# A change to a kernel

A Trainium2 kernel in Tile for eight cores. Each change is traced through the code before it is run; then its result is given, and at the end why.

## The inputs

From the reference program:

~~~python
kernel_name = 'mk_sandwich_d1_jaxref_r8_333c8b'
~~~

The reference program's inputs, by name, type and shape, before any split over the cores:

~~~text
L0_attn_hidden_states: bfloat16 [2, 1024, 512]
L0_attn_Wq: bfloat16 [512, 4096]
L0_attn_Wk: bfloat16 [512, 1024]
L0_attn_Wv: bfloat16 [512, 1024]
L0_attn_Wo: bfloat16 [4096, 512]
L0_ffn_w1: bfloat16 [1376, 512]
L0_ffn_w2: bfloat16 [1376, 512]
L0_ffn_w3: bfloat16 [512, 1376]
~~~

## The kernel

This version passes the check below.

~~~python
import math
import numpy as np
import ml_dtypes
from concourse import mybir, bass
from concourse.kernels.custom_comms.mesh import tile_mesh_allgather_device, tile_mesh_alltoall_device
F32 = mybir.dt.float32
BF = mybir.dt.bfloat16
FP16 = mybir.dt.float16
I16 = mybir.dt.int16
AF = mybir.ActivationFunctionType
OP = mybir.AluOpType
AX = mybir.AxisListType
GROUPS = [list(range(8))]
NT = 1024
CODE = [-1.0, -0.6961928009986877, -0.5250730514526367, -0.39491748809814453, -0.28444138169288635,
        -0.18477343022823334, -0.09105003625154495, 0.0, 0.07958029955625534, 0.16093020141124725,
        0.24611230194568634, 0.33791524171829224, 0.44070982933044434, 0.5626170039176941,
        0.7229568362236023, 1.0]
SCALE = 1.0 / math.sqrt(128.0)
EPS = 1e-5
def input_shard_spec():
    g = ("core_b", "hbm")
    all8 = ("core_a", "core_b", "hbm")
    return {
        "L0_attn_hidden_states": ("core_a", None, None),
        "L0_attn_Wq": (None, g),
        "L0_attn_Wk": (None, g),
        "L0_attn_Wv": (None, g),
        "L0_attn_Wo": (g, None),
        "L0_ffn_w1": (all8, None),
        "L0_ffn_w2": (all8, None),
        "L0_ffn_w3": (all8, None),
    }
def _tables():
    bf = ml_dtypes.bfloat16
    half = np.arange(64, dtype=np.float32)
    inv = 1.0 / 10000.0 ** (2.0 * half / 128)
    fr = np.arange(NT, dtype=np.float32)[None, :] * np.concatenate([inv, inv])[:, None]
    cos = np.cos(fr)
    sin = np.sin(fr)
    sin[64:] *= -1.0
    cs = np.stack([cos, sin], axis=1).reshape(128, 2, 2, 512).transpose(0, 2, 1, 3).reshape(128, 2048)
    p = np.arange(128)[:, None]
    a = np.arange(64)[None, :]
    band = ((p >= a) & (p <= a + 64)).astype(np.float32)
    mk = np.concatenate([band, band], axis=1)
    mk0 = np.concatenate([band * (p >= 64), band], axis=1)
    causal = (p <= np.arange(128)[None, :]).astype(np.float32)
    small = np.concatenate([np.eye(128, dtype=np.float32), mk, causal, (1.0 - mk) * -1e30, (1.0 - mk0) * -1e30], axis=1)
    sel = np.zeros((8, 16, 4, 2, 4, 16), np.float32)
    for r in range(8):
        for c in range(4):
            sel[r, :, c, r // 4, c, :] = np.eye(16)
    return small.astype(bf), cs.astype(bf), sel.reshape(128, 512).astype(bf)
class K:
    def t(self, tag, bufs, dt=BF, n=512):
        return self.w2.tile([128, n], dt, name=tag, bufs=bufs)
    def n(self, shape, dt):
        t = self.w2.tile([128, 2112], BF, name="n4", bufs=3)
        m = 1
        for v in shape[1:]:
            m *= v
        v = t[:].bitcast(dt)[0:shape[0], 0:m]
        if len(shape) == 3:
            v = v.rearrange("p (a b) -> p a b", a=shape[1])
        elif len(shape) == 4:
            v = v.rearrange("p (a b c) -> p a b c", a=shape[1], b=shape[2])
        return v
    def tr(self):
        return self.ps.tile([128, 1024], BF, name="tr", bufs=1)
    def zz(self):
        return self.ps.tile([128, 512], F32, name="zz", bufs=1)
PIECES = [(0, 4), (4, 4)]
def kernel(tc, ins, outs):
    nc = tc.nc
    k = K()
    with (
        nc.allow_low_precision("bf16 operands"),
        tc.sbuf_pool(name="const", bufs=1) as cp,
        tc.sbuf_pool(name="big", bufs=1) as big,
        tc.sbuf_pool(name="w2", bufs=2) as w2,
        tc.sbuf_pool(name="w3", bufs=3) as w3,
        tc.psum_pool(name="ps", bufs=1) as ps,
    ):
        nc.scalar.preload_act_table_set("natural_log_exp_and_others")
        k.cp, k.big, k.w2, k.w3, k.ps = cp, big, w2, w3, ps
        setup(tc, k, ins, outs)
        run(tc, k, False)
        flag = nc.values_load(k.bad[0:1, 0:1], min_val=0, max_val=128)
        with tc.If(flag > 0):
            nc.scalar.preload_act_table_set("natural_log_exp_and_others")
            load_x(nc, k)
            run(tc, k, True)
def setup(tc, k, ins, outs):
    nc = tc.nc
    cp, big = k.cp, k.big
    k.out = outs[0][:, :, :]
    k.x = ins["L0_attn_hidden_states"][:, :, :]
    small, cs, sel = _tables()
    t_small = nc.inline_tensor(small, name="tabsmall")
    t_cs = nc.inline_tensor(cs, name="tabcs")
    t_sel = nc.inline_tensor(sel, name="tabsel")
    k.sel = cp.tile([128, 512], BF, name="sel")
    tab = cp.tile([128, 640], BF, name="tab")
    k.wkv = cp.tile([128, 4, 512], BF, name="wkv")
    k.wq = cp.tile([128, 4, 1024], BF, name="wq")
    k.wo = cp.tile([128, 8, 512], BF, name="wo")
    k.tcs = [cp.tile([128, 2, 512], BF, name="tcs%d" % i) for i in range(2)]
    k.x0 = [k.w2.tile([128, 4, 512], BF, name="x4", bufs=2) for _ in range(2)]
    k.xr = cp.tile([128, len(PIECES), 512], BF, name="xr")
    xv = k.x.rearrange("b (c p) d -> b c p d", p=128)
    wq = ins["L0_attn_Wq"][:, :].rearrange("(k p) n -> p k n", p=128)
    k.xsrc = xv[0:1]
    def ldx(c, n=1):
        nc.sync.dma_start(out=k.x0[c // 4][:, c % 4:c % 4 + n, :],
                          in_=xv[0:1, c:c + n, :, :].rearrange("o c p d -> p (o c) d"))
    nc.scalar.dma_start(out=tab[:], in_=t_small[:, :])
    ldx(0)
    ldx(1)
    ldx(2, 2)
    nc.sync.dma_start(out=k.wkv[:, :, 0:256], in_=ins["L0_attn_Wk"][:, :].rearrange("(k p) n -> p k n", p=128))
    tv = t_cs[:, :].rearrange("p (h t f) -> p h t f", h=2, t=2)
    nc.sync.dma_start(out=k.tcs[0][:], in_=tv[:, 0])
    nc.sync.dma_start(out=k.wkv[:, :, 256:512], in_=ins["L0_attn_Wv"][:, :].rearrange("(k p) n -> p k n", p=128))
    nc.sync.dma_start(out=k.wq[:, :, 0:512], in_=wq[:, :, 0:512])
    k.nq = nf4_load(tc, k, ins)
    ldx(4, 4)
    nc.sync.dma_start(out=k.wq[:, :, 512:1024], in_=wq[:, :, 512:1024])
    nc.sync.dma_start(out=k.tcs[1][:], in_=tv[:, 1])
    nc.sync.dma_start(out=k.wo[:], in_=ins["L0_attn_Wo"][:, :].rearrange("(h p) n -> p h n", p=128))
    nc.sync.dma_start(out=k.sel[:], in_=t_sel[:, :])
    k.cos = [t[:, 0, :] for t in k.tcs]
    k.sin = [t[:, 1, :] for t in k.tcs]
    k.id = tab[:, 0:128]
    k.id16 = cp.tile([128, 128], FP16, name="id16")
    nc.vector.tensor_copy(k.id16[:], k.id)
    def band(i, bl=0):
        return tab[:, i * 128 + bl * 64:i * 128 + bl * 64 + 64].unsqueeze(1).to_broadcast([128, 4, 64])
    k.mk = tab[:, 128:192].unsqueeze(1).to_broadcast([128, 8, 64])
    k.nb, k.nb0 = [band(3)] * 2, [band(4), band(4, 1)]
    k.causal = cp.tile([128, 512], BF, name="causal")
    for bl in range(2):
        nc.gpsimd.tensor_copy(k.causal[:, bl * 256:(bl + 1) * 256].rearrange("p (h q) -> p h q", q=64), band(2, bl))
    k.causal = k.causal[:]
    k.reset = cp.tile([128, 512], BF, name="reset")
    nc.gpsimd.memset(k.reset[:], 1.0)
    nc.gpsimd.memset(k.reset[:].rearrange("p (c t) -> p c t", t=128)[:, :, 0:1], 0.0)
    k.reset = k.reset[:]
    k.eps = cp.tile([128, 1], F32, name="eps")[:]
    nc.vector.memset(k.eps, EPS)
    k.mhalf = cp.tile([128, 1], F32, name="mhalf")[:]
    nc.gpsimd.memset(k.mhalf, -0.5)
    k.ones2 = cp.tile([128, 1], BF, name="ones2")
    k.ones1 = cp.tile([128, 1], BF, name="ones1")
    nc.vector.memset(k.ones2[:], 2.0)
    nc.vector.memset(k.ones1[:], 1.0)
    warm_pe(nc, k, 13)
def warm_pe(nc, k, n, rhs=None):
    pt = k.zz()
    for _ in range(n):
        nc.tensor.matmul(pt[:], k.reset[:, 0:128], k.reset if rhs is None else rhs, start=True, stop=True)
NFW = 2112
NFN = 88064
def nf4_slot(k, i, dt=BF):
    v = k.dq[:].rearrange("p r f -> p (r f)")[:, i * NFW:(i + 1) * NFW]
    return v if dt == BF else v.bitcast(dt)
def nf4_load(tc, k, ins):
    nc = tc.nc
    k.dq = k.big.tile([128, 8, 2080], BF, name="dqall")
    q = nf4_slot(k, 0)
    nc.gpsimd.memset(q[:, 2048:NFW], 0.0)
    f1 = ins["L0_ffn_w1"][:, :].flatten()
    f2 = ins["L0_ffn_w2"][:, :].flatten()
    f3 = ins["L0_ffn_w3"][:, :].flatten()
    nc.sync.dma_start(out=q[0:43, 0:2048], in_=f1.rearrange("(p f) -> p f", f=2048))
    nc.sync.dma_start(out=q[43:86, 0:2048], in_=f2.rearrange("(p f) -> p f", f=2048))
    nc.sync.dma_start(out=q[86:128, 0:2048], in_=f3[0:42 * 2048].rearrange("(p f) -> p f", f=2048))
    nc.sync.dma_start(out=q[0:32, 2048:NFW], in_=f3[42 * 2048:NFN].rearrange("(p f) -> p f", f=64))
    return q
def nf4_steps(tc, k):
    nc = tc.nc
    big, w2 = k.big, k.w2
    W, N, NB = NFW, NFN, 33
    q = k.nq
    q3 = q.rearrange("p (b s) -> p b s", s=64)
    am = big.tile([128, NB], F32, name="nfam")
    for b0, b1 in ((0, 11), (11, 22), (22, NB)):
        nc.vector.tensor_reduce(out=am[:, b0:b1], in_=q3[:, b0:b1], axis=AX.X, op=OP.max, apply_absolute_value=True)
        yield
    rec = big.tile([128, NB], F32, name="nfrec")
    nc.vector.scalar_tensor_tensor(out=rec[:], in0=am[:], scalar=0.0, in1=am[:], op0=OP.is_equal, op1=OP.add)
    nc.vector.reciprocal(rec[:], rec[:])
    nc.vector.tensor_scalar(rec[:], rec[:], 32000.0, None, OP.mult)
    n16 = nf4_slot(k, 1, I16)
    n3 = n16.rearrange("p (b s) -> p b s", s=64)
    for b0, b1 in ((0, 11), (11, 22), (22, NB)):
        nc.vector.tensor_tensor(out=n3[:, b0:b1], in0=q3[:, b0:b1],
                                in1=rec[:, b0:b1].unsqueeze(2).to_broadcast([128, b1 - b0, 64]), op=OP.mult)
        yield
    c16 = [float(np.float16(c)) for c in CODE]
    ring = nf4_slot(k, 2, FP16)[:, 0:2048].rearrange("p (s f) -> p s f", s=4)
    dq = q
    turn = 0
    for c0 in range(0, W, 512):
        n = min(512, W - c0)
        pt = psum(k, "og", 1)[:, 0:n]
        for i in range(1, 16):
            bound = float((np.float32(CODE[i - 1]) + np.float32(CODE[i])) * np.float32(0.5)) * 32000.0
            if i >= 8:
                op, d = OP.is_gt, c16[i] - c16[i - 1]
            else:
                op, d = OP.is_le, c16[i - 1] - c16[i]
            t = ring[:, turn % 4, 0:n]
            turn += 1
            nc.vector.tensor_scalar(t, n16[:, c0:c0 + n], bound, d, op, OP.mult)
            nc.tensor.matmul(pt, k.id16[:], t, start=(i == 1), stop=(i == 15))
            if i % 5 == 0 and i < 15:
                yield
        nb = n // 64
        nc.vector.tensor_tensor(out=dq[:, c0:c0 + n].rearrange("p (b s) -> p b s", s=64),
                                in0=pt.rearrange("p (b s) -> p b s", s=64),
                                in1=am[:, c0 // 64:c0 // 64 + nb].unsqueeze(2).to_broadcast([128, nb, 64]), op=OP.mult)
        yield
    scr = nc.dram_tensor("nfscr", [3 * N], BF)[:]
    nc.sync.dma_start(out=scr[0:128 * 2048].rearrange("(p f) -> p f", f=2048), in_=dq[:, 0:2048])
    nc.sync.dma_start(out=scr[128 * 2048:3 * N].rearrange("(p f) -> p f", f=64), in_=dq[0:32, 2048:W])
    w12 = nf4_slot(k, 4)[0:86, 0:2048].rearrange("p (t f) -> p t f", t=4)
    w3n = nf4_slot(k, 5)[0:64, 0:1376]
    nc.sync.dma_start(out=w12, in_=scr[0:2 * N].rearrange("(t p f) -> p t f", p=86, f=512))
    nc.sync.dma_start(out=w3n, in_=scr[2 * N:3 * N].rearrange("(p f) -> p f", f=1376))
    k.w12, k.w3n = w12, w3n
    yield
def nf4_gather(tc, k):
    nc = tc.nc
    big = k.big
    w12, w3n = k.w12, k.w3n
    mine = k.n([128, 2080], BF)
    for w in range(2):
        pt = k.tr()[:, 0:688].rearrange("p (a b c) -> p a b c", a=4, b=2)
        for dk in range(4):
            for r in range(2):
                nc.tensor.transpose(pt[:, dk, r, :], w12[:, w * 2 + r, dk * 128:(dk + 1) * 128], k.id[0:86, 0:86])
        nc.scalar.activation(mine[:, w * 688:(w + 1) * 688], pt.rearrange("p a b c -> p (a b c)"), AF.Copy)
    pt = k.tr()[:, 0:704].rearrange("p (a b) -> p a b", a=11)
    for j in range(11):
        m = 128 if j < 10 else 96
        nc.tensor.transpose(pt[0:m, j, :], w3n[:, j * 128:j * 128 + m], k.id[0:64, 0:64])
    m3 = mine[:, 1376:2080].rearrange("p (j d) -> p j d", d=64)
    nc.scalar.activation(m3[:, 0:10, :], pt[:, 0:10, :], AF.Copy)
    nc.scalar.activation(m3[0:96, 10, :], pt[0:96, 10, :], AF.Copy)
    nc.vector.memset(m3[96:128, 10, :], 0.0)
    flat = k.dq[:].rearrange("p r f -> p (r f)")
    k.w12g = flat[:, 0:11008].rearrange("p (a h) -> p a h", a=8)
    w3g = flat[:, 11008:16640].rearrange("p (r f) -> p r f", r=8)
    k.w3g = w3g.rearrange("p r (j d) -> p r j d", d=64)
    tile_mesh_allgather_device(tc, flat[:, 0:11008].rearrange("p (a r i) -> p a r i", a=8, r=8),
                               mine[:, 0:1376].rearrange("p (a i) -> p a i", a=8), "R P a i -> S P a R i", replica_groups=GROUPS)
    tile_mesh_allgather_device(tc, w3g, mine[:, 1376:2080], "R P F -> S P R F", replica_groups=GROUPS)
def ln_stats(nc, k, src, name, pool=True):
    P = src.shape[0]
    st = k.w3.tile([128, 6], F32, name="st", bufs=5)[0:P]
    mv = k.w3.tile([128, 2], F32, name="mv", bufs=5)[0:P]
    rs = k.w3.tile([128, 1], F32, name="rs", bufs=5)[0:P]
    nc.vector.bn_stats(out=st, in_=src)
    nc.vector.bn_aggr(out=mv, in_=st)
    if pool:
        nc.vector.tensor_scalar(rs, mv[:, 1:2], EPS, None, OP.add)
        nc.gpsimd.tensor_tensor(out=rs, in0=rs, in1=k.mhalf[0:P], op=OP.pow)
    else:
        nc.scalar.activation(rs, mv[:, 1:2], AF.Ln, bias=k.eps[0:P])
        nc.scalar.activation(rs, rs, AF.Exp, scale=-0.5)
    return mv, rs
def psum(k, tag, bufs):
    return k.ps.tile([128, 512], F32, name=tag, bufs=bufs)
def tr4(k):
    return k.tr()[:, 0:512].rearrange("p (a b) -> p a b", a=4)
def sub_max(nc, k, acc, sb):
    pt = tr4(k)
    for i in range(4):
        nc.tensor.transpose(pt[:, i, :], sb[:, i * 128:(i + 1) * 128], k.id)
    nm = k.w3.tile([128, 4], BF, name="nm")
    nc.vector.tensor_reduce(out=nm[:], in_=pt, axis=AX.X, op=OP.max, negate=True)
    for i in range(4):
        nc.tensor.matmul(acc[:, i * 128:(i + 1) * 128], nm[:, i:i + 1].to_broadcast([128, 128]), k.id,
                         start=False, stop=(i == 3), skip_group_check=True)
def share_x(tc, k):
    for i, (c0, n) in enumerate(PIECES):
        recv = k.w2.tile([128, 4, 512], BF, name="rx", bufs=2)
        tile_mesh_alltoall_device(tc, recv[:], k.x0[i][:], "R (S a) c f -> S (R a) c f", replica_groups=GROUPS)
        for b in range(2):
            for c in range(n):
                p0 = (b * n + c) * 16
                tc.nc.sync.dma_start(out=k.xr[p0:p0 + 16, i, :], in_=recv[b * 64:b * 64 + 16, c, :])
def load_x(nc, k):
    k.x0 = [k.w2.tile([128, 4, 512], BF, name="x4", bufs=2) for _ in range(2)]
    for hf in range(2):
        nc.sync.dma_start(out=k.x0[hf][:], in_=k.xsrc[:, hf * 4:hf * 4 + 4].rearrange("o c p d -> p (o c) d"))
class Run:
    def __init__(self, tc, k, safe):
        self.tc, self.k, self.nc, self.safe = tc, k, tc.nc, safe
        nc = self.nc
        def bt(shape, dt, name):
            return k.big.tile(shape, dt, name=name)
        self.kr = bt([128, 2, NT + 64], BF, "kr")
        self.krp = bt([128, 2, NT + 64], BF, "krp")
        self.kt = bt([128, 2, NT], BF, "kt")
        self.ktT = bt([128, 2, 8, 128], BF, "ktT")
        self.E = {}
        self.V = bt([128, 8, 256], BF, "V")
        self.Vs = bt([128, 8, 256], BF, "Vs")
        self.gk = bt([128, 2, 8, 2], F32, "gk")
        self.av = bt([128, 2, 8], F32, "av")
        self.rk = bt([128, 2, 8], F32, "rk")
        self.rq = bt([128, 2, 2, 2, 8], F32, "rq")
        self.rs = bt([128, 8, 2, 4], F32, "rs")
        self.R = {}
        self.xnT = [None, None]
        self.q = {}
        self.oT = {}
        nc.gpsimd.memset(self.kr[:, :, 0:64], 0.0)
        nc.gpsimd.memset(self.krp[:, :, 0:64], 0.0)
        nc.gpsimd.memset(self.Vs[0:64, 0, :], 0.0)
    def norm(self, hf):
        k, nc = self.k, self.nc
        xnT = k.w2.tile([128, 4, 512], BF, name="xnT", bufs=2)
        self.xnT[hf] = xnT
        V, Vs = self.V, self.Vs
        mv4 = k.w3.tile([128, 4, 2], F32, name="mv4", bufs=2)
        rs4 = k.w3.tile([128, 4], F32, name="rs4", bufs=2)
        for cl in range(4):
            st = k.w3.tile([128, 6], F32, name="st", bufs=5)
            nc.vector.bn_stats(out=st[:], in_=k.x0[hf][:, cl, :])
            nc.vector.bn_aggr(out=mv4[:, cl, :], in_=st[:])
            if cl % 2 and (hf == 0 or cl == 3):
                a = cl - 1 if hf == 0 else 0
                nc.scalar.activation(rs4[:, a:cl + 1], mv4[:, a:cl + 1, 1], AF.Ln, bias=k.eps)
                nc.scalar.activation(rs4[:, a:cl + 1], rs4[:, a:cl + 1], AF.Exp, scale=-0.5)
        for cl in range(4):
            xn = k.t("xn", 2)
            nc.vector.tensor_scalar(xn[:], k.x0[hf][:, cl, :], mv4[:, cl, 0:1], rs4[:, cl:cl + 1], OP.subtract, OP.mult)
            if hf == 0:
                pt = psum(k, ("a", "s", "og", "os")[cl], 1)[:].bitcast(BF)[:, 0:512].rearrange("p (a b) -> p a b", a=4)
            else:
                pt = tr4(k)
            for dk in range(4):
                nc.tensor.transpose(pt[:, dk, :], xn[:, dk * 128:(dk + 1) * 128], k.id)
            if hf == 0 and cl % 2:
                nc.vector.tensor_copy(xnT[:, :, cl * 128:(cl + 1) * 128], pt)
            else:
                nc.scalar.activation(xnT[:, :, cl * 128:(cl + 1) * 128], pt, AF.Copy)
    def values(self, hf):
        k, nc = self.k, self.nc
        xnT = self.xnT[hf]
        V, Vs = self.V, self.Vs
        for cl in range(4):
            c = hf * 4 + cl
            pv = psum(k, "pj", 2)
            for dk in range(4):
                nc.tensor.matmul(pv[:, 0:256], xnT[:, dk, cl * 128:(cl + 1) * 128], k.wkv[:, dk, 256:512],
                                 start=(dk == 0), stop=(dk == 3))
            nc.scalar.activation(V[:, c, :], pv[:, 0:256], AF.Copy)
            nc.gpsimd.tensor_copy(Vs[64:128, c, :], V[0:64, c, :])
            if c < 7:
                nc.gpsimd.tensor_copy(Vs[0:64, c + 1, :], V[64:128, c, :])
    def keys(self, hf, kv):
        k, nc = self.k, self.nc
        t0 = hf * 512
        xnT, kr, krp, kt = self.xnT[hf], self.kr, self.krp, self.kt
        if kv == 0:
            self.E[hf] = k.w2.tile([128, 2, 512], BF, name="E", bufs=1)
        E = self.E[hf]
        pk = psum(k, "pj", 2)
        for dk in range(4):
            nc.tensor.matmul(pk[:], k.wkv[:, dk, kv * 128:(kv + 1) * 128], xnT[:, dk, :],
                             start=(dk == 0), stop=(dk == 3))
        kb = k.t("kb", 2)
        ek = k.t("ek", 2)
        ab = k.t("kx", 2)
        eb = k.t("f", 4, F32)
        nc.scalar.activation(ab[:], pk[:], AF.Abs)
        nc.scalar.activation(kb[:], pk[:], AF.Copy)
        nc.scalar.activation(eb[:], ab[:], AF.Exp, scale=-1.0)
        if self.safe:
            sub_max(nc, k, pk, kb)
        nc.scalar.activation(ek[:], pk[:], AF.Exp)
        nc.scalar.activation(eb[:], eb[:], AF.Ln, bias=1.0)
        nc.vector.scalar_tensor_tensor(out=eb[:], in0=kb[:], scalar=0.0, in1=eb[:], op0=OP.min, op1=OP.subtract)
        Gs = k.t("f", 4, F32)[:]
        nc.vector.tensor_tensor_scan(out=Gs, data0=k.reset, data1=eb[:], initial=0.0, op0=OP.mult, op1=OP.add)
        G3 = Gs.rearrange("p (c t) -> p c t", t=128)
        nc.vector.tensor_copy(self.gk[:, kv, hf * 4:hf * 4 + 4, :], G3[:, :, 63:128:64])
        Gc = k.t("f", 4, F32)
        nc.vector.tensor_tensor(out=Gc[:].rearrange("p (c t) -> p c t", t=128), in0=G3,
                                in1=G3[:, :, 63:64].to_broadcast([128, 4, 128]), op=OP.subtract)
        nc.scalar.activation(E[:, kv, :], Gc[:], AF.Exp, scale=1.0 / 16)
        wk = k.t("kx", 2)
        nc.scalar.activation(wk[:], Gc[:], AF.Exp, scale=-1.0 / 16)
        self.kt_done = nc.vector.tensor_tensor(out=kt[:, kv, t0:t0 + 512], in0=ek[:], in1=wk[:], op=OP.mult)
        zz = k.zz()
        for i in range(4):
            nc.tensor.matmul(zz[:, i:i + 1], ek[:, i * 128:(i + 1) * 128], k.ones1[:, 0:1], start=True, stop=True,
                             skip_group_check=True)
        nc.vector.reciprocal(self.rk[:, kv, hf * 4:hf * 4 + 4], zz[:, 0:4])
        m1 = k.t("pm", 2)
        m2 = k.t("pm", 2)
        sn = k.sin[hf]
        mul = (nc.gpsimd if hf or kv == 0 else nc.vector).tensor_tensor
        mul(out=m1[:], in0=kb[:], in1=k.cos[hf], op=OP.mult)
        mul(out=m2[0:64, :], in0=kb[64:128, :], in1=sn[64:128, :], op=OP.mult)
        mul(out=m2[64:128, :], in0=kb[0:64, :], in1=sn[0:64, :], op=OP.mult)
        krs = kr[:, kv, 64 + t0:64 + t0 + 512]
        mul(out=krs, in0=m1[:], in1=m2[:], op=OP.add)
        self.krp_done = self.kt_done
        if not self.rotated(hf, kv):
          with self.tc.issue_after(self.kt_done.ins):
            nc.vector.tensor_copy(krp[0:64, kv, 64 + t0:64 + t0 + 512], krs[64:128, :])
            self.krp_done = nc.vector.tensor_copy(krp[64:128, kv, 64 + t0:64 + t0 + 512], krs[0:64, :])
    def turn_keys(self, hf, kv):
        k, nc, kt, krp = self.k, self.nc, self.kt, self.krp
        t0 = hf * 512
        krs = self.kr[:, kv, 64 + t0:64 + t0 + 512]
        p4 = tr4(k)
        for i in range(4):
            nc.tensor.transpose(p4[:, i, :], kt[:, kv, t0 + i * 128:t0 + (i + 1) * 128], k.id)
        with self.tc.issue_after(self.krp_done.ins):
            nc.vector.tensor_tensor(out=self.ktT[:, kv, hf * 4:hf * 4 + 4, :], in0=p4,
                                    in1=self.rk[:, kv, hf * 4:hf * 4 + 4].unsqueeze(2).to_broadcast([128, 4, 128]),
                                    op=OP.mult)
    def decays(self, hf, kv):
        k, nc = self.k, self.nc
        gk = self.gk
        c0, c1 = max(hf * 4, 1), hf * 4 + 4
        d = k.w3.tile([128, 4], F32, name="dd")[:, 0:c1 - c0]
        nc.vector.tensor_tensor(out=d, in0=gk[:, kv, c0 - 1:c1 - 1, 1], in1=gk[:, kv, c0 - 1:c1 - 1, 0], op=OP.subtract)
        nc.vector.tensor_tensor(out=d, in0=d, in1=gk[:, kv, c0:c1, 0], op=OP.add)
        nc.scalar.activation(self.av[:, kv, c0:c1], d, AF.Exp, scale=1.0 / 16)
    def state(self, kv, c):
        k, nc = self.k, self.nc
        gk, av, R, V = self.gk, self.av, self.R, self.V
        if c == 0:
            return
        pu = psum(k, "pj", 2)
        nc.tensor.matmul(pu[:, 0:128], self.ktT[:, kv, c - 1, :], V[:, c - 1, kv * 128:(kv + 1) * 128],
                         start=True, stop=(c == 1))
        if c > 1:
            nc.tensor.matmul(pu[:, 0:128], k.id, R[kv, c - 1][:], start=False, stop=True)
        R[kv, c] = k.w3.tile([128, 128], BF, name="R", bufs=6)
        nc.scalar.activation(R[kv, c][:], pu[:, 0:128], AF.Copy, scale=av[:, kv, c:c + 1])
    def finish(self, late, after):
        with self.tc.issue_after(after.ins):
            for a, b in late:
                self.nc.vector.tensor_tensor(out=a, in0=a, in1=b, op=OP.add)
    def rotated(self, hf, kv):
        return hf == 1
    def queries(self, hf, kv):
        k, nc = self.k, self.nc
        t0 = hf * 512
        xnT = self.xnT[hf]
        qc = k.w2.tile([128, 2048], BF, name="qc")
        qs = k.w2.tile([128, 2048], BF, name="qs")
        qt = k.w2.tile([128, 2048], BF, name="qt")
        self.q[hf, kv] = qc, qs, qt
        def blocks(t):
            return t.rearrange("p (b q) -> p b q", q=64)
        def head(t, h):
            return t[:].rearrange("p (b h q) -> p b h q", h=4, q=64)[:, :, h, :]
        cos, sin, E = blocks(k.cos[hf]), blocks(k.sin[hf]), blocks(self.E[hf][:, kv, :])
        late = []
        for h in range(4):
            pq = psum(k, "pj", 2)
            ch = (kv * 4 + h) * 128
            for dk in range(4):
                nc.tensor.matmul(pq[:], k.wq[:, dk, ch:ch + 128], xnT[:, dk, :], start=(dk == 0), stop=(dk == 3))
            qb = k.t("qb", 4)
            nc.scalar.activation(qb[:], pq[:], AF.Copy)
            if self.safe:
                sub_max(nc, k, pq, qb)
            if h % 2 == 0:
                eq = k.t("eq", 2, n=1024)
            e = eq[:].rearrange("p (b h q) -> p b h q", h=2, q=64)[:, :, h % 2, :]
            nc.scalar.activation(e, blocks(pq[:]), AF.Exp)
            qv = blocks(qb[:])
            qch, qsh = head(qc, h), head(qs, h)
            nc.vector.tensor_tensor(out=qch, in0=qv, in1=cos, op=OP.mult)
            mul = (nc.gpsimd if (hf, kv) == (0, 1) else nc.vector).tensor_tensor
            if self.rotated(hf, kv):
                nc.gpsimd.tensor_tensor(out=qsh[0:64], in0=qv[64:128], in1=sin[64:128], op=OP.mult)
                nc.gpsimd.tensor_tensor(out=qsh[64:128], in0=qv[0:64], in1=sin[0:64], op=OP.mult)
            else:
                mul2 = (nc.gpsimd if hf == 0 and (kv == 1 or h < 3) else nc.vector).tensor_tensor
                mul2(out=qsh, in0=qv, in1=sin, op=OP.mult)
            self.last = mul(out=head(qt, h), in0=e, in1=E, op=OP.mult)
            if self.rotated(hf, kv):
                late.append((qch, qsh))
                if h >= 2:
                    with self.tc.issue_after(self.last.ins):
                        a, b = late.pop(0)
                        nc.vector.tensor_tensor(out=a, in0=a, in1=b, op=OP.add)
            if h % 2:
                zz = k.zz()
                for i in range(8):
                    nc.tensor.matmul(zz[:, i:i + 1], eq[:, i * 128:(i + 1) * 128], k.ones2[:, 0:1], start=True, stop=True,
                                     skip_group_check=True)
                nc.vector.reciprocal(self.rq[:, hf, kv, h // 2, :], zz[:, 0:8])
        return late
    def attend(self, hf, kv, cl):
        k, nc, safe = self.k, self.nc, self.safe
        kr, krp, kt, V, Vs, R = self.kr, self.krp, self.kt, self.V, self.Vs, self.R
        qc, qs, qt = self.q[hf, kv]
        if kv == 0 and cl == 0:
            self.oT[hf] = k.w2.tile([128, 8, 512], BF, name="oT", bufs=1)
        oT = self.oT[hf]
        c = hf * 4 + cl
        ck = slice(cl * 128, (cl + 1) * 128)
        vv = slice(kv * 128, (kv + 1) * 128)
        def h4(t):
            return t.rearrange("p (b h q) -> p b h q", b=2, h=4)
        psS = psum(k, "s", 1)
        biased = safe or hf == 0
        if biased:
            for bl in range(2):
                nc.tensor.matmul(psS[:, bl * 256:(bl + 1) * 256], k.id, (k.nb0 if c == 0 else k.nb)[bl],
                                 start=(bl == 0), stop=False, skip_group_check=True)
        for bl in range(2):
            w0 = c * 128 + bl * 64
            q0 = (cl * 2 + bl) * 256
            o = psS[:, bl * 256:(bl + 1) * 256]
            rot = self.rotated(hf, kv)
            nc.tensor.matmul(o, kr[:, kv, w0:w0 + 128], qc[:, q0:q0 + 256],
                             start=(not biased), stop=rot, skip_group_check=True)
            if not rot:
                nc.tensor.matmul(o, krp[:, kv, w0:w0 + 128], qs[:, q0:q0 + 256],
                                 start=False, stop=True, skip_group_check=True)
        if safe:
            sb = k.t("p", 3)
            nc.scalar.activation(sb[:], psS[:], AF.Copy)
            sub_max(nc, k, psS, sb)
        p = k.t("p", 3)
        self.last_exp = nc.scalar.activation(p[:], psS[:], AF.Exp, scale=SCALE)
        pA = psum(k, "a", 1)
        nc.tensor.matmul(pA[:], kt[:, kv, c * 128:(c + 1) * 128], qt[:, cl * 512:(cl + 1) * 512], start=True, stop=True)
        am = k.t("am", 2)
        lam = self.lam = nc.vector.scalar_tensor_tensor(out=am[:], in0=pA[:], scalar=self.rk[:, kv, c:c + 1], in1=k.causal,
                                       op0=OP.mult, op1=OP.mult)
        pm = p
        if not biased:
            pm = k.t("pm", 2)
            nc.vector.tensor_tensor(out=pm[:].rearrange("p (b q) -> p b q", q=64), in0=p[:].rearrange("p (b q) -> p b q", q=64), in1=k.mk, op=OP.mult)
        pg = psum(k, "og" if hf else "a", 1)
        for h in range(4):
            hs = slice(h * 128, (h + 1) * 128)
            nc.tensor.matmul(pg[:, hs], am[:, hs], V[:, c, vv], start=True, stop=(c == 0), skip_group_check=True)
            if c > 0:
                nc.tensor.matmul(pg[:, hs], qt[:, cl * 512 + h * 128:cl * 512 + (h + 1) * 128], R[kv, c][:], start=False, stop=True, skip_group_check=True)
        t2 = k.t("t2", 2)
        for h in range(4):
            hs = slice(h * 128, (h + 1) * 128)
            self.t2_last = nc.scalar.activation(t2[:, hs], pg[:, hs], AF.Copy, scale=self.rq[:, hf, kv, h % 2, cl * 2 + h // 2:cl * 2 + h // 2 + 1])
        zz = k.zz()
        for h in range(4):
            hs = slice(h * 128, (h + 1) * 128)
            nc.tensor.matmul(zz[:, h:h + 1], pm[:, hs], k.ones2[:, 0:1], start=True, stop=True, skip_group_check=True)
        po = psum(k, "os", 1)
        for h in range(4):
            hs = slice(h * 128, (h + 1) * 128)
            self.po_last = nc.tensor.matmul(po[:, hs], pm[:, hs], (V if h // 2 else Vs)[:, c, vv], start=True, stop=True,
                             skip_group_check=True)
        nc.vector.reciprocal(self.rs[:, c, kv, :], zz[:, 0:4])
        ob = k.t("ob", 2)
        fused = hf == 1 or kv == 1
        if not fused:
            for h in range(4):
                hs = slice(h * 128, (h + 1) * 128)
                nc.scalar.activation(ob[:, hs], po[:, hs], AF.Copy, scale=self.rs[:, c, kv, h:h + 1])
            last = lam
            nc.gpsimd.tensor_tensor(out=ob[:], in0=ob[:], in1=t2[:], op=OP.add)
        for h in range(4 if fused else 0):
            hs = slice(h * 128, (h + 1) * 128)
            last = nc.vector.scalar_tensor_tensor(out=ob[:, hs], in0=po[:, hs], scalar=self.rs[:, c, kv, h:h + 1],
                                                  in1=t2[:, hs], op0=OP.mult, op1=OP.add)
        pt = k.tr()
        for h in range(4):
            hs = slice(h * 128, (h + 1) * 128)
            nc.tensor.transpose(pt[:, hs], ob[:, hs], k.id)
        nc.scalar.activation(oT[:, kv * 4:kv * 4 + 4, ck].rearrange("p h (b q) -> p b h q", b=2), h4(pt[:, 0:512]), AF.Copy)
        return last
    def project(self, hf, cl, part, slot):
        k, nc = self.k, self.nc
        pw = psum(k, "pj", 2)
        for h in range(8):
            nc.tensor.matmul(pw[:], self.oT[hf][:, h, cl * 128:(cl + 1) * 128], k.wo[:, h, :], start=(h == 0), stop=(h == 7))
        nc.scalar.activation(part[:, slot, :], pw[:], AF.Copy)
    def exchange(self, part, n, recv=None):
        k = self.k
        if recv is None:
            recv = k.w2.tile([128, 4, 512], BF, name="rx", bufs=2)[:]
        tile_mesh_alltoall_device(self.tc, recv, part, "R (S a) c f -> S (R a) c f", replica_groups=GROUPS)
        return recv
def raise_flags(tc, k, r):
    nc = tc.nc
    m = k.t("f", 4, F32)[:, 0:144]
    nc.vector.tensor_copy(m[:, 0:16], r.rk[:].rearrange("p a b -> p (a b)"))
    nc.vector.tensor_copy(m[:, 16:80], r.rq[:].rearrange("p a b c d -> p (a b c d)"))
    nc.vector.tensor_copy(m[:, 80:144], r.rs[:].rearrange("p a b c -> p (a b c)"))
    g = k.t("f", 4, F32)[:, 0:144]
    nc.vector.tensor_scalar(g, m, 2.0 ** -50, None, OP.is_ge)
    nc.vector.tensor_scalar(m, m, 2.0 ** 50, None, OP.is_le)
    nc.vector.tensor_tensor(out=g, in0=g, in1=m, op=OP.mult)
    ok = k.w3.tile([128, 1], F32, name="fok", bufs=1)
    nc.vector.tensor_reduce(out=ok[:], in_=g, axis=AX.X, op=OP.min)
    fb = k.w3.tile([128, 1], BF, name="fb", bufs=1)
    nc.vector.tensor_scalar(fb[:], ok[:], 0.5, None, OP.is_lt)
    pt = k.zz()
    nc.tensor.matmul(pt[0:1, 0:1], k.ones1[:], fb[:], start=True, stop=True)
    mine = k.w3.tile([1, 16], BF, name="fmine", bufs=1)
    nc.vector.tensor_copy(mine[:], pt[0:1, 0:1].to_broadcast([1, 16]))
    every = k.w3.tile([1, 8, 16], BF, name="fevery", bufs=1)
    tile_mesh_allgather_device(tc, every[:], mine[:], "R P F -> S P R F", replica_groups=GROUPS)
    bad = k.w3.tile([1, 1], F32, name="fbad", bufs=1)
    nc.vector.tensor_reduce(out=bad[:], in_=every[:].rearrange("p r f -> p (r f)"), axis=AX.X, op=OP.max)
    k.bad = k.w3.tile([1, 1], mybir.dt.int32, name="fint", bufs=1)
    nc.vector.tensor_copy(k.bad[:], bad[:])
def run(tc, k, safe):
    r = Run(tc, k, safe)
    steps = nf4_steps(tc, k) if not safe else iter(())
    def attend(hf, kv, cl, n, late=()):
        if cl < 3:
            r.state(kv, hf * 4 + cl + 1)
        last = r.attend(hf, kv, cl)
        r.finish(late, r.lam)
        if not safe:
            with tc.issue_after(last.ins):
                for _ in range(n):
                    next(steps, None)
    def part():
        return k.w2.tile([128, 4, 512], BF, name="x4", bufs=2)
    r.norm(0)
    r.keys(0, 0)
    r.queries(0, 0)
    r.turn_keys(0, 0)
    r.values(0)
    r.decays(0, 0)
    attend(0, 0, 0, 3)
    r.keys(0, 1)
    r.turn_keys(0, 1)
    r.decays(0, 1)
    attend(0, 0, 1, 4)
    attend(0, 0, 2, 4)
    r.norm(1)
    if not safe:
        share_x(tc, k)
    attend(0, 0, 3, 4)
    r.queries(0, 1)
    r.values(1)
    r.keys(1, 0)
    attend(0, 1, 0, 2)
    r.turn_keys(1, 0)
    r.decays(1, 0)
    r.keys(1, 1)
    attend(0, 1, 1, 2)
    pt = part()
    r.project(0, 0, pt, 0)
    late = r.queries(1, 0)
    r.turn_keys(1, 1)
    r.decays(1, 1)
    attend(0, 1, 2, 2)
    r.state(0, 4)
    r.project(0, 1, pt, 1)
    attend(0, 1, 3, 2, late)
    r.state(1, 4)
    late = r.queries(1, 1)
    if not safe:
        with tc.issue_after(r.last.ins):
            for _ in range(4):
                next(steps, None)
    r.project(0, 2, pt, 2)
    r.project(0, 3, pt, 3)
    recv0 = r.exchange(pt[:], 4)
    pt = part()
    recv1 = []
    rx = k.w2.tile([128, 4, 512], BF, name="rx", bufs=2)
    def send(cl):
        recv1.append(r.exchange(pt[:, cl - 1:cl + 1], 2, rx[:, cl - 1:cl + 1]))
    pre = ffn_pre_steps(tc, k, 0, [recv0])
    for cl in range(4):
        for kv in range(2):
            attend(1, kv, cl, 0, late)
            late = ()
            if cl * 2 + kv in (4, 5, 6):
                with tc.issue_after(r.lam.ins):
                    pre0 = next(pre)
            if cl == 0 and kv == 0 and not safe:
                nf4_gather(tc, k)
        if cl:
            with tc.issue_after(r.po_last.ins):
                r.project(1, cl - 1, pt, cl - 1)
        if cl == 2:
            send(1)
    r.project(1, 3, pt, 3)
    send(3)
    if not safe:
        raise_flags(tc, k, r)
    pre1 = ffn_pre(tc, k, 1, recv1)
    with tc.issue_after(r.t2_last.ins):
        tc.nc.scalar.preload_act_table_set("silu_and_others")
        ffn_post(tc, k, 0, *pre0)
    ffn_post(tc, k, 1, *pre1)
def ffn_pre_steps(tc, k, piece, recvs):
    nc = tc.nc
    w2 = k.w2
    c0, n = PIECES[piece]
    hp = n * 16
    P = 2 * hp
    at = psum(k, "pj", 2)[:]
    c = 0
    for recv in recvs:
        for u in range(recv.shape[1]):
            last = nc.tensor.matmul(at, k.sel[:, c * 128:(c + 1) * 128], recv[:, u, :], start=(c == 0), stop=(c == 3))
            c += 1
    if piece == 1:
        k.summed = last
    mv, rs = ln_stats(nc, k, at, "b")
    yield
    y1 = k.t("f", 4, F32)[0:P]
    nc.vector.scalar_tensor_tensor(out=y1, in0=at, scalar=rs, in1=k.xr[0:P, piece, :], op0=OP.mult, op1=OP.add)
    off = k.w3.tile([128, 1], F32, name="off", bufs=2)[0:P]
    nc.gpsimd.tensor_tensor(out=off, in0=mv[:, 0:1], in1=rs, op=OP.mult)
    mv, rs = ln_stats(nc, k, y1, "c")
    yield
    xn = k.t("xn", 2)[0:P]
    nc.vector.tensor_scalar(xn, y1, mv[:, 0:1], rs, OP.subtract, OP.mult)
    pt = tr4(k)
    for dk in range(4):
        nc.tensor.transpose(pt[:, dk, 0:P], xn[:, dk * 128:(dk + 1) * 128], k.id[0:P, 0:P])
    xT = k.t("xT", 2)[:].rearrange("p (a b) -> p a b", a=4)
    nc.scalar.activation(xT[:, :, 0:P], pt[:, :, 0:P], AF.Copy)
    yield xT, y1, off
def ffn_pre(tc, k, piece, recvs):
    return list(ffn_pre_steps(tc, k, piece, recvs))[-1]
def ffn_post(tc, k, piece, xT, y1, off):
    nc = tc.nc
    w2, w3 = k.w2, k.w3
    c0, n = PIECES[piece]
    P = n * 32
    hT = k.n([128, 11, 128], BF)
    pf = psum(k, "pj", 2)[0:P]
    js = [0, 4, 8, 11]
    def gate_up(g):
        j0, j1 = js[g], js[g + 1]
        pg = psum(k, ("a", "og")[g % 2], 1)[:].rearrange("p (j t) -> p j t", t=128)
        pu = psum(k, ("s", "os")[g % 2], 1)[:].rearrange("p (j t) -> p j t", t=128)
        for w, dst in ((0, pg), (1, pu)):
            for j in range(j0, j1):
                m = 128 if j < 10 else 96
                for dk in range(4):
                    nc.tensor.matmul(dst[0:m, j - j0, 0:P], k.w12g[:, w * 4 + dk, j * 128:j * 128 + m], xT[:, dk, 0:P],
                                     start=(dk == 0), stop=(dk == 3), skip_group_check=True)
        sg = k.t("kb", 2)[:].rearrange("p (j t) -> p j t", t=128)
        for p, a, b in (((128, j0, j1),) if j1 < 11 else ((128, j0, 10), (96, 10, 11))):
            v = (slice(0, p), slice(a - j0, b - j0), slice(0, P))
            nc.scalar.activation(sg[v], pg[v], AF.Silu)
            nc.vector.tensor_tensor(out=hT[0:p, a:b, 0:P], in0=sg[v], in1=pu[v], op=OP.mult)
    def down(g):
        for j in range(js[g], js[g + 1]):
            m = 128 if j < 10 else 96
            nc.tensor.matmul(pf, hT[0:m, j, 0:P], k.w3g[0:m, :, j, :], start=(j == 0), stop=(j == 10), skip_group_check=True)
    gate_up(0)
    with tc.issue_after(k.summed.ins):
        gate_up(1)
        down(0)
        gate_up(2)
        down(1)
        down(2)
    mv, rs = ln_stats(nc, k, pf, "d")
    yo = k.t("f", 4, F32)[0:P]
    nc.vector.scalar_tensor_tensor(out=yo, in0=pf, scalar=rs, in1=y1, op0=OP.mult, op1=OP.add)
    nc.vector.scalar_tensor_tensor(out=off, in0=mv[:, 0:1], scalar=rs, in1=off, op0=OP.mult, op1=OP.add)
    yb = k.t("ek", 2)[0:P]
    nc.vector.tensor_scalar(yb, yo, off, None, OP.subtract)
    ev = w2.tile([128, 8, 512], BF, name="ev", bufs=1)
    ovw = k.out.rearrange("b (c r a) d -> b c a r d", c=8, r=8)
    hp = n * 16
    q = 4
    with tc.collective(replica_groups=GROUPS, shared_outs=[ev[:]], sems=q) as cc:
        for b in range(q):
            r = slice(b * P // q, (b + 1) * P // q)
            cc.remote_dma_broadcast_einops(ev[r], yb[r], remote_sem=cc.sems[b], repeat="R p f -> S p R f")
        for b in range(q):
            cc.wait_inc(cc.sems[b], 16, acquire=[ev[b * P // q:(b + 1) * P // q]])
    for b in range(2):
        for c in range(n):
            p0 = (b * n + c) * 16
            (nc.sync, nc.scalar)[c % 2].dma_start(out=ovw[b, c0 + c], in_=ev[p0:p0 + 16, :, :])
~~~

## The check

Each version is built for the chip and then run in the instruction-level simulator with its race detector on. The run must end, and the outputs must be finite and agree with the reference within bounds. A version can fail by a data race, a semaphore race, a deadlock, NaN or inf, wrong values, a read of memory that it has not written, or a refusal by the build. The simulator fills memory that was never written with NaN and refuses most reads of bytes that still belong to an earlier tile. Tile gives a tile its slot at its first write; tiles of one tag take their slots in the order in which the code first writes them, while other ready work may be reordered; a deadlock over slots is found when the kernel is built. The race detector takes semaphore waits and drains, with what follows from them, as order. Queue order serves between TensorE's matmuls and transposes, except in the row-tile case below; on another engine it does not order a compute instruction's write after an earlier compute instruction's read, whatever the distance. It also counts as data races, when nothing orders them, two engines on one PSUM bank and 32-partition quadrant, reads included; two matmuls from different row tiles of one tiling mode into one bank and quadrant; and two Pool instructions in which different Q7 cores both read or both write the same 16 partitions, the cores being counted from each operand's start partition. A wait on an engine's compute instruction covers its earlier compute instructions. Most reads of SBUF or PSUM bytes last written under another tensor's name are refused, padding included.

## Change 1, to the kernel above

~~~diff
--- before.py
+++ after.py
@@ -2,6 +2,7 @@
 import numpy as np
 import ml_dtypes
 from concourse import mybir, bass
+from concourse.libnrt import PhysicalAddress, get_dma_mask_from_physical, logical_to_physical_core_id
 from concourse.kernels.custom_comms.mesh import tile_mesh_allgather_device, tile_mesh_alltoall_device
 F32 = mybir.dt.float32
 BF = mybir.dt.bfloat16
@@ -703,8 +704,8 @@
     pre1 = ffn_pre(tc, k, 1, recv1)
     with tc.issue_after(r.t2_last.ins):
         tc.nc.scalar.preload_act_table_set("silu_and_others")
-        ffn_post(tc, k, 0, *pre0)
-    ffn_post(tc, k, 1, *pre1)
+        ffn_post(tc, k, 0, safe, *pre0)
+    ffn_post(tc, k, 1, safe, *pre1)
 def ffn_pre_steps(tc, k, piece, recvs):
     nc = tc.nc
     w2 = k.w2
@@ -737,7 +738,7 @@
     yield xT, y1, off
 def ffn_pre(tc, k, piece, recvs):
     return list(ffn_pre_steps(tc, k, piece, recvs))[-1]
-def ffn_post(tc, k, piece, xT, y1, off):
+def ffn_post(tc, k, piece, safe, xT, y1, off):
     nc = tc.nc
     w2, w3 = k.w2, k.w3
     c0, n = PIECES[piece]
@@ -779,7 +780,25 @@
     nc.vector.tensor_scalar(yb, yo, off, None, OP.subtract)
     ev = w2.tile([128, 8, 512], BF, name="ev", bufs=1)
     ovw = k.out.rearrange("b (c r a) d -> b c a r d", c=8, r=8)
-    hp = n * 16
+    if piece == 1 and not safe:
+        gather0(tc, ev, yb)
+    else:
+        gather(tc, ev, yb, P)
+    for b in range(2):
+        for c in range(n):
+            p0 = (b * n + c) * 16
+            (nc.sync, nc.scalar)[c % 2].dma_start(out=ovw[b, c0 + c], in_=ev[p0:p0 + 16, :, :])
+def gather0(tc, ev, yb):
+    with tc.collective(replica_groups=GROUPS, shared_outs=[ev[:]], sems=1) as cc:
+        for arm in tc.SwitchCoreId([mybir.EngineType.Pool], n=256):
+            rank = arm.logical % 8
+            chip = [logical_to_physical_core_id(arm.logical - rank + r, arm.node_id_4) for r in range(8)]
+            to = PhysicalAddress.from_phys(chip[0], node_id=arm.node_id_4)
+            masks = [get_dma_mask_from_physical(c, chip[0]) for c in chip]
+            cc.remote_dma(ev[:, rank, :], yb, remote_sem=cc.sems[0], pid=to.pnc, routing_id=to.rid, dma_engine_mask=masks[rank])
+            if rank == 0:
+                cc.wait_inc(cc.sems[0], sum(bin(m).count("1") for m in masks), acquire=[ev[:]])
+def gather(tc, ev, yb, P):
     q = 4
     with tc.collective(replica_groups=GROUPS, shared_outs=[ev[:]], sems=q) as cc:
         for b in range(q):
@@ -787,7 +806,3 @@
             cc.remote_dma_broadcast_einops(ev[r], yb[r], remote_sem=cc.sems[b], repeat="R p f -> S p R f")
         for b in range(q):
             cc.wait_inc(cc.sems[b], 16, acquire=[ev[b * P // q:(b + 1) * P // q]])
-    for b in range(2):
-        for c in range(n):
-            p0 = (b * n + c) * 16
-            (nc.sync, nc.scalar)[c % 2].dma_start(out=ovw[b, c0 + c], in_=ev[p0:p0 + 16, :, :])
~~~

### Trace

1. The hunks in order.
   - Import: adds `PhysicalAddress`, `get_dma_mask_from_physical` and `logical_to_physical_core_id`.
   - `run`: both `ffn_post` calls gain `safe`, and the signature of `ffn_post` follows.
   - `ffn_post`: drops `hp`. It then picks `gather0(tc, ev, yb)` for piece 1 in the first run, else `gather(tc, ev, yb, P)`. The output loop moves up behind the choice.
   - `gather0`: one semaphore, a `SwitchCoreId` on Pool, one `remote_dma` per core into `ev[:, rank, :]`, and a wait in one arm only.
   - `gather`: the old block with q=4.
   - The tile is `ev`, tag "ev", bufs=1, [128, 8, 512] BF.

2. Signature and names. `ffn_post(tc, k, 0, safe, *pre0)` gives piece=0, safe, then the three values xT, y1, off, matching `(tc, k, piece, safe, xT, y1, off)`. `hp` has no remaining use in `ffn_post`; the output loop uses `n` and `p0`. `gather` reads its arguments and the module's `GROUPS`. The comprehension variable `c` in `masks` does not leak. This closes.

3. Which path runs when. Run one has safe=False: piece 0 takes `gather`, piece 1 takes `gather0`. Run two, under `tc.If(flag > 0)`, has safe=True and takes `gather` twice. With ordinary inputs the flag should be 0, so the result of `gather0` is the final one for chunks 4 to 7.

4. Piece 0 through `gather`. P = 4*32 = 128. For b=0, r = 0:32, with the broadcast on sems[0] and a wait of 16; for b=1, r = 32:64; for b=3, r = 96:128 on sems[3]. Every core issues a broadcast with `repeat="R p f -> S p R f"`, so each core's `ev` gets all eight slices on all 128 partitions. These are the old lines unchanged. The output DMAs then read p0 = 0, 16, ..., 112, each [16, 8, 512]. The tile is filled on every core before it is read.

5. Shapes in `gather0`. `ev[:, rank, :]` is [128, 512] BF; `yb` is `k.t("ek", 2)[0:128]`, also [128, 512] BF. No cast is asked for, and both sides are SBUF, which a DMA can reach. Rank 0 lands in bytes 0:1024 of each partition, rank 3 in 3072:4096, rank 7 in 7168:8192. The slices are disjoint, so the eight senders do not overlap at the receiver.

6. Target of each send. `chip` lists the physical ids of the group's cores 0 to 7. `to = PhysicalAddress.from_phys(chip[0], ...)` is always core 0.
   - Arm rank 0 sends to core 0.
   - Arm rank 3 sends to core 0, slice 3.
   - Arm rank 7 sends to core 0, slice 7.
   Core 0 receives 8 slices. Cores 1 to 7 receive none, and no arm sends to `chip[1]` or any later one.

7. Count at core 0. Could the wait pass early or never? The wait is the sum of the bits in the eight masks, and the sender of rank r uses `masks[r]`. If each engine in a mask posts one increment, the total equals the wait exactly. The Trainium skill's page "DMA: Bandwidth & Descriptors" says each participating engine's last descriptor adds one after its data lands, and only the full count means that all data is there. The mask helper's body and how `remote_dma` spreads over a mask are left out, so the exact number is not shown; nothing printed contradicts it. Since the wait needs the full sum and acquires `ev[:]`, core 0's output DMAs follow complete data.

8. The other cores' semaphore. On ranks 1 to 7 `cc.sems[0]` gets no increment and no wait, so no hang arises from it there. The closing lines of `tc.collective` are not printed, and no deadlock follows from what is.

9. Readiness of core 0. Could a peer's write into core 0's `ev` overtake the piece 0 output DMAs there? The collective names `shared_outs=[ev[:]]`, as the piece 0 collective does for the same slot. The code of the ready exchange is left out; the declaration still covers all of `ev`, so no new gap is visible.

10. Who reads `ev` after `gather0`? The loop `for b in range(2): for c in range(n)` stands outside any rank test. It runs on all eight cores: first trip p0=0, `ev[0:16, :, :]` into `ovw[0, 4]` from sync; a middle trip b=1, c=0, p0=64; last trip p0=112 into `ovw[1, 7]` from scalar. On core 3, who wrote `ev[0:16, :, :]` of this piece? By step 6, nobody: its own arm writes to core 0's SBUF, not to its local tile.

11. What do those bytes hold on core 3? `ev = w2.tile([128, 8, 512], BF, name="ev", bufs=1)` is called once per `ffn_post`, so the second tile reuses the only slot of tag "ev". The bytes there were last written by the broadcasts of piece 0, addressed to the earlier tile. The check refuses most reads of bytes that still belong to an earlier tile. The first output DMA of piece 1 on cores 1 to 7 therefore meets such bytes on all 8 ranks' slices. `shared_outs` declares the tile, but moves no data into it.

12. Would it matter less if only core 0's output were compared? The DMA is still executed on the other cores, and the refusal concerns the read, not the later comparison. If the read were allowed, cores 1 to 7 would store chunks 0 to 3's values in chunks 4 to 7 of their outputs, which would be a wrong-value fault if those outputs are compared.

13. Removed waits. The four `wait_inc(..., 16)` on every core are replaced by one wait in arm 0. On cores 1 to 7 neither the data nor the wait remains; with no writer into the second `ev`, there is no pair of accesses for a race on it there.

14. Weighing. The read in step 11 happens on every schedule on seven of eight cores. The mask count is unseen and only possible; a hang or build refusal has no printed line behind it. Wrong values would come only after the refused read. The forecast is a refused stale read of `ev` in the piece 1 output DMAs.

Verdict before the run: it reads memory that it has not written, or goes out of bounds (chance of passing: 9 in 100).

### Result

The version read memory that it had not written, or went out of bounds.

~~~text
concourse.bass_interp.WorkerFailure: Worker process crashed during simulation: 2 (exit code 1), 3 (exit code 1), 5 (exit code 1), 6 (exit code 1), 7 (exit code 1), 8 (exit code 1)
Worker 2 raised RuntimeError: Attempt to read data for sbuf tensor ev_2389 (id: 279) accessed memory that's potentially conflicting with
- ev_2240 (line 781, id: 269)
(The other workers' errors are in this exception's `raised`, and on stderr.)
~~~

## Why change 1 failed

Another version passed the same check. Against the failing version:

~~~diff
--- before.py
+++ after.py
@@ -780,17 +780,19 @@
     nc.vector.tensor_scalar(yb, yo, off, None, OP.subtract)
     ev = w2.tile([128, 8, 512], BF, name="ev", bufs=1)
     ovw = k.out.rearrange("b (c r a) d -> b c a r d", c=8, r=8)
+    def store():
+        for b in range(2):
+            for c in range(n):
+                p0 = (b * n + c) * 16
+                (nc.sync, nc.scalar)[c % 2].dma_start(out=ovw[b, c0 + c], in_=ev[p0:p0 + 16, :, :])
     if piece == 1 and not safe:
-        gather0(tc, ev, yb)
+        gather0(tc, ev, yb, store)
     else:
         gather(tc, ev, yb, P)
-    for b in range(2):
-        for c in range(n):
-            p0 = (b * n + c) * 16
-            (nc.sync, nc.scalar)[c % 2].dma_start(out=ovw[b, c0 + c], in_=ev[p0:p0 + 16, :, :])
-def gather0(tc, ev, yb):
+        store()
+def gather0(tc, ev, yb, store):
     with tc.collective(replica_groups=GROUPS, shared_outs=[ev[:]], sems=1) as cc:
-        for arm in tc.SwitchCoreId([mybir.EngineType.Pool], n=256):
+        for arm in tc.SwitchCoreId([mybir.EngineType.Pool, mybir.EngineType.SP, mybir.EngineType.Activation], n=256):
             rank = arm.logical % 8
             chip = [logical_to_physical_core_id(arm.logical - rank + r, arm.node_id_4) for r in range(8)]
             to = PhysicalAddress.from_phys(chip[0], node_id=arm.node_id_4)
@@ -798,6 +800,7 @@
             cc.remote_dma(ev[:, rank, :], yb, remote_sem=cc.sems[0], pid=to.pnc, routing_id=to.rid, dma_engine_mask=masks[rank])
             if rank == 0:
                 cc.wait_inc(cc.sems[0], sum(bin(m).count("1") for m in masks), acquire=[ev[:]])
+                store()
 def gather(tc, ev, yb, P):
     q = 4
     with tc.collective(replica_groups=GROUPS, shared_outs=[ev[:]], sems=q) as cc:
~~~

In `gather0` the target is `to = PhysicalAddress.from_phys(chip[0], ...)`, so all eight cores push into core 0's `ev`. The piece 1 `ev` on cores 1 to 7 gets no write. The output loop stands outside every rank test and reads `ev[p0:p0 + 16, :, :]` on all cores. The tag has `bufs=1`, so those bytes still belong to the piece 0 tile. The message names that pair: `ev_2389` read over `ev_2240`. In the original kernel the same loop was protected because each core received every broadcast.

The deciding rule, no read of bytes still under an earlier tile's name, comes from the check and the message; the missing writer comes from the code.

The repair wraps the loop in `store()`. It calls it after `gather` on that path and, for piece 1 of the first run, only inside the arm under `if rank == 0:`, so nothing reads `ev` after the join of `gather0`. The `SwitchCoreId` list gains SP and Activation, the engines that issue the stores. The stale read is gone. But cores 1 to 7 then store nothing for chunks 4 to 7 in the first run, so the read is cured without giving them the result.

On a chip the code would store piece 0 values into those rows on seven cores (not run). Whether anything reads those outputs is not printed.

The trace in hindsight. The forecast was right, by the right cause: steps 10 and 11 decided it, after step 6 fixed core 0 as the only target.
Step 13 is false in "neither the data nor the wait remains": an arm may announce a smaller total, and the join pads it up to the largest, so a dependent after the join still waits for core 0's count. Step 8's "gets no increment and no wait" fails for the same reason: the padding is an increment and the later store is a dependent.
The result confirms the refused read. Steps 7, 8 and 9 leaned on left-out lines for the mask count, the collective's close and the ready exchange; the passing version, with the same sends and sum, supports 7 in the simulator.

To carry over. When an all-to-all-cores gather becomes a gather to one core, check that every later read of the destination is confined to that core, because on the others a one-slot tile still holds the earlier piece. A count padded at a join supplies no data.
